# A change to a kernel

A Trainium2 kernel in raw Bass. Each change is traced through the code before it is run; then its result is given, and at the end why.

## The inputs

From the reference program:

~~~python
kernel_name = 'mk_metaformer_d2_conv_nchw128_r2_36a2cf'
~~~

The reference program's inputs, by name, type and shape:

~~~text
x: float32 [4, 64, 128, 128]
L0_conv_s_ll: float32 [64]
L0_conv_s_lh: float32 [64]
L0_conv_s_hl: float32 [64]
L0_conv_s_hh: float32 [64]
L0_conv_w1: float32 [64, 256]
L0_conv_b1: float32 [64]
L0_conv_w2: float32 [256, 64]
L0_conv_b2: float32 [256]
L0_ffn_gate_w: float32 [32, 64]
L0_ffn_gate_b: float32 [32]
L0_ffn_weight1: float32 [32, 65, 256]
L0_ffn_weight2: float32 [32, 257, 64]
L1_conv_w_ud: float32 [64, 64, 9]
L1_conv_w_du: float32 [64, 64, 9]
L1_conv_w_lr: float32 [64, 64, 9]
L1_conv_w_rl: float32 [64, 64, 9]
L1_ffn_router_w: float32 [64, 8]
L1_ffn_router_b: float32 [8]
L1_ffn_expert_w: float32 [8, 64, 64]
L1_ffn_expert_b: float32 [8, 64]
~~~

## The kernel

This version passes the check below. Parts that the changes do not touch are left out, as marked.

~~~python
import numpy as np
import concourse.bass as bass
from concourse import mybir
from contextlib import ExitStack
F32 = mybir.dt.float32
F32R = mybir.dt.float32r
BF16 = mybir.dt.bfloat16
U32 = mybir.dt.uint32
ACT = mybir.ActivationFunctionType
ALU = mybir.AluOpType
AXX = mybir.AxisListType.X
P = 128
B, C, H, W = 4, 64, 128, 128
HP, WP = H // 2, W // 2
JR = 4
N = JR * W
NG = HP // JR
CHUNKS = NG * B
# ... lines 19 to 21 left out
XBUFS = 10
# ... lines 23 to 32 left out
def wait(engine, sem, count):
    if not isinstance(count, int) or count > 0:
        engine.wait_ge(sem, count)
def settle(engine, sem):
    engine.sem_inc(sem, 1)
# ... lines 38 to 49 left out
class Chain:
    def __init__(self, engine, sem, base=0, count=0):
        self.engine, self.sem, self.base, self.count = engine, sem, base, count
    def __call__(self, instruction):
        self.count += 1
        instruction.then_inc(self.sem, 1)
        self.engine.wait_ge(self.sem, self.base + self.count)
# ... lines 57 to 61 left out
class Mem:
    def __init__(self, nc, ctx, phase):
        self.nc, self.ctx, self.phase = nc, ctx, phase
    def sb(self, name, shape, dt=F32):
        return self.ctx.enter_context(self.nc.sbuf_tensor(f"{self.phase}_{name}", shape, dt))
    def ps(self, name, shape=(P, 512), dt=F32):
        return self.ctx.enter_context(self.nc.psum_tensor(f"{self.phase}_{name}", list(shape), dt))
    def sem(self, name):
        return self.ctx.enter_context(self.nc.semaphore(f"{self.phase}_{name}"))
    def sems(self, name, n):
        return [self.sem(f"{name}{i}") for i in range(n)]
# ... lines 73 to 75 left out
        sp.dma_start(dst, src, allow_slow_non_contiguous=True).then_inc(g.mix_loaded, 16)
# ... lines 77 to 82 left out
class Views:
    def __init__(self, tensor, at):
        self.tensor, self.at = tensor, at
    def take(self, *shape, parts=P):
# ... lines 87 to 93 left out
        sizes = {c: s for c, s in zip(names, shape)}
        return v.rearrange(f"p ({' '.join(names)}) -> p {' '.join(names)}", **sizes)
def setup_block0(nc, g, a):
    with ExitStack() as ctx:
# ... lines 98 to 110 left out
        loaded, ident_ready, const_ready = m.sem("loaded"), m.sem("ident"), m.sem("const")
        turned, gate_blocks, gate_centred = m.sem("turned"), m.sem("gblk"), m.sem("gcen")
        rec_ready, rec_turned, exp_ready, chain, done = (
            m.sem("rec"), m.sem("recT"), m.sem("es"), m.sem("chain"), m.sem("done"))
# ... lines 115 to 117 left out
        with nc.Block() as block:
# ... lines 119 to 122 left out
                for h in range(2):
                    part = slice(h * C, h * C + C)
                    load(w1n[:, :, h], a["w1"].rearrange("o (j c) -> o j c", j=4))
                    load(gwn[:, h], a["gate_w"])
                    load(w2n[part, :, 0:C], a["w2"].rearrange("(j c) o -> c j o", j=4))
                    load(w2n[part, :, C:C + 1], a["b2"].rearrange("(j c o) -> c j o", j=4, o=1))
                    for j, s in enumerate(("s_ll", "s_lh", "s_hl", "s_hh")):
                        load(s4[part, j:j + 1], a[s].rearrange("(c o) -> c o", o=1))
                load(g.b1[0:C], a["b1"].rearrange("(c o) -> c o", o=1))
                for q in range(4):
                    load(g.gate_b[q * E0:q * E0 + E0, :], a["gate_b"].rearrange("(e o) -> e o", o=1))
                load(g.w2bias, a["weight2"][:, HID:HID + 1, :].rearrange("e h o -> e (h o)"))
                sp.wait_ge(loaded, 16 * NL)
            @block.gpsimd
            def _(pool):
                pool.memset(g.ident, 0.0).then_inc(ident_ready, 1)
                pool.wait_ge(ident_ready, 1)
                pool.affine_select(out=g.ident, in_=g.ident, compare_op=ALU.not_equal, fill=1.0,
                                   base=0, pattern=[[-1, P]], channel_multiplier=1).then_inc(ident_ready, 1)
            @block.vector
            def _(dve):
                link = Chain(dve, chain)
                link(dve.memset(g.J[:], 0.0))
                dve.memset(g.J[0:C, 0:C], 1.0 / C)
                dve.memset(g.J[C:P, C:P], 1.0 / C)
                dve.memset(g.eps[:, 0:1], EPS_C)
                dve.memset(g.eps[:, 1:2], EPS_T)
                dve.memset(gtb[:], 0.0)
                dve.memset(g.b1[C:P], 0.0)
                dve.memset(g.E[:, TOK:TOK + PAD], SENTINEL)
                dve.memset(sg[0:C], 1.0)
                link(dve.memset(sg[C:P], -1.0))
                dve.wait_ge(ident_ready, 2)
                dve.tensor_tensor(g.Cm[:], g.ident, g.J[:], ALU.subtract).then_inc(const_ready, 1)
                dve.wait_ge(loaded, 16 * NL)
                dve.scalar_tensor_tensor(tmp[:, 0], w2n[:, 1], sg[:], w2n[:, 0], ALU.mult, ALU.add)
                link(dve.scalar_tensor_tensor(tmp[:, 1], w2n[:, 3], sg[:], w2n[:, 2], ALU.mult, ALU.add))
                dve.tensor_tensor(tmp[:, 2], tmp[:, 0], tmp[:, 1], ALU.add)
                link(dve.tensor_tensor(tmp[:, 3], tmp[:, 0], tmp[:, 1], ALU.subtract))
                dve.tensor_scalar(g.b2c[:], tmp[:, 2:4, C], 0.5, None, ALU.mult)
                dve.tensor_scalar(bcomb[:], bcast(tmp[:, 2:4, 0:C], 2, 2), 0.5, None, ALU.mult).then_inc(rec_ready, 1)
                dve.wait_ge(turned, 1)
                for h in range(2):
                    last = dve.tensor_copy(gtb[h * C:h * C + C, h * E0:h * E0 + E0],
                                           psG[h * C:h * C + C, 0:E0])
                last.then_inc(gate_blocks, 1)
                dve.wait_ge(exp_ready, 1)
                link(dve.tensor_scalar(es[:], es[:], 0.5, None, ALU.mult))
                dve.tensor_tensor(es[:, 1:2], es[:, 1:2], sg[:], ALU.mult)
                link(dve.tensor_tensor(es[:, 3:4], es[:, 3:4], sg[:], ALU.mult))
                T = psT[:, 0:4 * C].rearrange("p (j o) -> p j o", j=4)
                dve.tensor_scalar(tmp[:, 0, 0:C], T[:, 0], es[:, 0:1], None, ALU.mult)
                link(dve.tensor_scalar(tmp[:, 1, 0:C], T[:, 2], es[:, 2:3], None, ALU.mult))
                dve.scalar_tensor_tensor(tmp[:, 2, 0:C], T[:, 1], es[:, 1:2], tmp[:, 0, 0:C], ALU.mult, ALU.add)
                link(dve.scalar_tensor_tensor(tmp[:, 3, 0:C], T[:, 3], es[:, 3:4], tmp[:, 1, 0:C],
                                              ALU.mult, ALU.add))
                dve.tensor_tensor(g.Alow[:, 0], tmp[:, 2, 0:C], tmp[:, 3, 0:C], ALU.add)
                link(dve.tensor_tensor(g.Alow[:, 1], tmp[:, 2, 0:C], tmp[:, 3, 0:C], ALU.subtract))
                dve.wait_ge(rec_turned, 1)
                link(dve.tensor_copy(g.Brec, psB[:, 0:2 * P].rearrange("p (v c) -> p v c", v=2)))
                dve.wait_ge(gate_centred, 1)
                link(dve.tensor_copy(g.Gc, psG[:, 256:256 + 2 * E0]))
            @block.scalar
            def _(act):
                act.wait_ge(loaded, 16 * NL)
                act.activation(es[:], s4[:], ACT.Exp).then_inc(exp_ready, 1)
            @block.tensor
            def _(pe):
                pe.wait_ge(ident_ready, 2)
                pe.wait_ge(loaded, 16 * NL)
                for j in range(4):
                    pe.transpose(psT[:, j * C:j * C + C], w1n[:, j].rearrange("o h c -> o (h c)"), g.ident[0:C, 0:C])
                pe.transpose(psG[:, 0:E0], gwn[:].rearrange("e h c -> e (h c)"), g.ident[0:E0, 0:E0]).then_inc(turned, 1)
                pe.wait_ge(rec_ready, 1)
                for v in range(2):
                    last = pe.transpose(psB[:, v * P:v * P + P], bcomb[:, v].rearrange("p r c -> p (r c)"), g.ident)
                last.then_inc(rec_turned, 1)
                pe.wait_ge(const_ready, 1)
                pe.wait_ge(gate_blocks, 1)
                pe.matmul(psG[:, 256:256 + 2 * E0], g.Cm[:], gtb[:], start=True, stop=True,
# ... lines 203 to 209 stand in the diff
        xc = [m.ps("xc0"), m.ps("xc1")]
        va, rec, tc, tt, lg, tv = (m.ps(n) for n in ("va", "rec", "tc", "tt", "lg", "tv"))
        xin, x1_out, tok_out = m.sems("xin", XBUFS), m.sems("x1o", XBUFS), m.sems("tko", 4)
        s = {n: m.sem(n) for n in (
# ... lines 214 to 222 stand in the diff
        tok_dst = g.x1tok.rearrange("b j w x -> b w j x")
        steps = range(CHUNKS + LAG)
        def now(c):
            return 0 <= c < CHUNKS
        def buf(c):
            return xr[c % XBUFS]
        with nc.Block() as block:
            @block.sync
            def _(sp):
# ... lines 232 to 237 stand in the diff
                                     x_src[c % B, t][:, c // B * JR:c // B * JR + JR, :]).then_inc(xin[c % XBUFS], 16)
                def load_experts(q):
                    e = slice(q * E0 // 8, (q + 1) * E0 // 8)
                    sp.dma_start(g.W1[0:C + 1, e], a["weight1"][e].rearrange("e d h -> d e h")
                                 ).then_inc(g.experts_loaded, 16)
                    for t in range(2):
                        sp.dma_start(g.W2[:, e, t, :], a["weight2"][e, t * P:t * P + P, :].rearrange(
                            "e p o -> p e o")).then_inc(g.experts_loaded, 16)
                def store_x1(c):
                    wait(sp, s["x1"], c + 1)
                    sp.dma_start(g.x1s[c:c + 1].rearrange("t p n -> p (t n)"), buf(c)).then_inc(x1_out[c % XBUFS], 16)
                def store_tokens(c):
                    wait(sp, s["tcopied"], c + 1)
                    sp.dma_start(tok_dst[c % B][:, c // B * JR:c // B * JR + JR, :],
                                 ts[c % 4].rearrange("p (j x) -> p j x", j=JR)).then_inc(tok_out[c % 4], 16)
                for c in range(AHEAD):
                    load(c)
                for sem in g.setup_sems:
                    sp.sem_clear(sem)
                for c in steps:
                    if now(c + AHEAD):
                        load(c + AHEAD)
                    if 8 <= c < 16:
                        load_experts(c - 8)
                    if now(c - 3):
                        store_x1(c - 3)
                    if now(c - 4):
                        store_tokens(c - 4)
                for u in range(XBUFS):
                    sp.wait_ge(x1_out[u], 16 * len(range(u, CHUNKS, XBUFS)))
                for u in range(4):
                    sp.wait_ge(tok_out[u], 16 * (CHUNKS // 4))
            @block.tensor
            def _(pe):
                pe.wait_ge(exact_ready, 1)
                def centre(c):
                    wait(pe, s["xparts"], c + 1)
                    wait(pe, s["normed"], c - 1)
                    pe.matmul(xc[c % 2][:], Cmr[:], xh[c % 2][:], start=True, stop=False)
                    pe.matmul(xc[c % 2][:], Cmr[:], xl[c % 2][:], start=False, stop=True).then_inc(s["centred"], 1)
                def variance(c):
                    wait(pe, s["parts"], c + 1)
                    wait(pe, s["lnv"], c)
                    pe.matmul(va[:], Jr[:], sq_hi[:], start=True, stop=False)
                    pe.matmul(va[:], Jr[:], sq_lo[:], start=False, stop=True).then_inc(s["var"], 1)
# ... lines 283 to 289 stand in the diff
                    last.then_inc(s["low"], 1)
                def gate_logits(pair):
                    wait(pe, s["x1"], 2 * pair + 2)
                    wait(pe, s["glog"], pair)
                    for half in range(2):
                        last = pe.matmul(lg[half * C:half * C + C, :], g.Gc, buf(2 * pair + half), start=True, stop=True)
                    last.then_inc(s["logits"], 2)
                def token_variance(pair, c):
                    wait(pe, s["tsquared"], 2 * pair + 2)
                    wait(pe, s["low_s"], min(c + 1, CHUNKS))
                    for half in range(2):
                        last = pe.matmul(tv[half * C:half * C + C, :], g.J[:, C - E0:C + E0], tsq[half],
# ... lines 302 to 310 stand in the diff
                        last = pe.transpose(tt[:, j * P:j * P + P], buf(c)[:, j * W:j * W + W], g.ident)
                    last.then_inc(s["tturned"], 1)
                def restore(c):
                    wait(pe, s["low_s"], c + 1)
                    wait(pe, s["x1"], c)
                    for v in range(2):
                        last = pe.matmul(rec[:, v * (N // 2):(v + 1) * (N // 2)], g.Brec[:, v], lowS[c % 2],
                                         start=True, stop=True)
                    last.then_inc(s["rec"], 1)
                for c in steps:
                    if now(c):
# ... lines 322 to 334 stand in the diff
            @block.scalar
            def _(act):
                load_ln_exp(nc, act)
                def square(c):
                    wait(act, s["centred"], c + 1)
                    wait(act, s["parts"], c - 1)
                    act.activation(sq[c % 2], xc[c % 2][:], ACT.Square).then_inc(s["squared"], 1)
                def log_of_variance(c):
                    wait(act, s["var"], c + 1)
                    wait(act, s["normed"], c - 1)
                    act.activation(rr[c % 2], va[:], ACT.Ln, bias=g.eps[:, 0:1]).then_inc(s["lnv"], 1)
                def rstd(c):
                    act.wait_ge(s["lnv"], c + 1)
                    act.activation(rr[c % 2], rr[c % 2], ACT.Exp, scale=-0.5).then_inc(s["rstd"], 1)
                def copy_low(c):
                    wait(act, s["low"], c + 1)
                    wait(act, s["rec"], c - 1)
                    act.activation(lowS[c % 2], tv[:, 0:N // 2], ACT.Identity, bias=g.b1[:]).then_inc(s["low_s"], 1)
                def token_rstd(pair):
                    wait(act, s["tvar"], 2 * pair + 2)
                    wait(act, s["glog"], pair)
                    act.activation(trs, tv[:], ACT.Ln, bias=g.eps[:, 1:2]).then_inc(s["tln"], 1)
                    act.wait_ge(s["tln"], pair + 1)
                    act.activation(trs, trs, ACT.Exp, scale=-0.5).then_inc(s["trstd"], 1)
                def token_square(c):
                    wait(act, s["tcentred"], c + 1)
                    wait(act, s["tvar"], c - 1)
                    act.activation(tsq[c % 2], tc[:], ACT.Square).then_inc(s["tsquared"], 1)
                for c in steps:
                    if now(c):
                        square(c)
                    if now(c - 1):
                        log_of_variance(c - 1)
                    if now(c - 2):
# ... lines 369 to 378 stand in the diff
                    wait(pool, s["high"], c + 1)
# ... lines 380 to 405 stand in the diff
                    last.then_inc(s["x1"], 1)
                def high_of_square(c):
                    wait(dve, s["squared"], c + 1)
                    wait(dve, s["var"], c)
                    dve.tensor_copy(sq_hi[:], sq[c % 2]).then_inc(s["high"], 1)
                def normalise(c):
                    wait(dve, s["rstd"], c + 1)
                    wait(dve, s["low"], c - 1)
                    dve.tensor_tensor(nn[c % 2], xc[c % 2][:], rr[c % 2], ALU.mult).then_inc(s["normed"], 1)
                def copy_tokens(c):
                    wait(dve, s["tturned"], c + 1)
                    wait(dve, tok_out[c % 4], c // 4 * 16)
                    dve.tensor_copy(ts[c % 4], tt[:]).then_inc(s["tcopied"], 1)
                def scale_logits(pair):
                    k, p = divmod(pair, B // 2)
                    wait(dve, s["trstd"], pair + 1)
# ... lines 422 to 438 stand in the diff
                        copy_tokens(c - 3)
def expert_choice(nc, g, a):
    with ExitStack() as ctx:
        m = Mem(nc, ctx, "ec")
        v = Views(g.X, 0)
        e2 = [v.take(TOK + PAD), v.take(TOK + PAD)]
        v = Views(g.X, g.small_at)
        gath, xcg = v.take(2, K0, C), v.take(2, K0, C)
        sqg = gath
        mx, swapm, sel64, sele = v.take(2, 8), v.take(P), v.take(2 * E0), v.take(E0, B)
        own, oth, hpc, thr = v.take(2, 17), v.take(2, 17), v.take(1), v.take(K0)
        mg, nb, zt, rz, base = v.take(2), v.take(2), v.take(2), v.take(2), v.take(2)
        oT = v.take(2, 2, 2, E0)
        v.at -= 4 * K0 * K0
        cmp1, cmp2 = v.take(2, K0, K0), v.take(2, K0, K0)
        cnt, chosen, lst, lst2, wgt = (v.take(2, K0) for _ in range(5))
        jf = v.take(2, K0)
        mean, var, pooled = v.take(2, K0), v.take(2, K0), v.take(2, C)
        pT, hT = v.take(P), v.take(2, E0 * B)
        idx = m.sb("idx", [P, 2, K0], U32)
        jdx = m.sb("jdx", [P, 2, K0], U32)
        rows = m.sb("rows", [P, 2, K0], U32)
        psw, pso, psp, psh, pst = (m.ps(n) for n in ("psw", "pso", "psp", "psh", "pst"))
        chain, swap_ready, swapped, biased, exped, packed, swapped2, rows_ready, gathered = (
            m.sem(n) for n in ("chain", "swr", "sw", "nb", "exp", "pk", "sw2", "rows", "gath"))
        indexed, vln, vexp, pooled_r, poolT, pT_r, hid_r, hT_r, out_r, oT_r, outT_r, done = (
            m.sem(n) for n in ("mi", "vln", "vexp", "pool", "poolT", "pT", "hid", "hT", "out", "oT", "outT", "dn"))
        pair_of = [g.E[:, 0:TOK], g.E[:, TOK + PAD:2 * TOK + PAD]]
        padded = [g.E[:, 0:TOK + PAD], g.E[:, TOK:2 * TOK + PAD]]
        data_of = [e2[0][:, 0:TOK], e2[1][:, PAD:TOK + PAD]]
# ... lines 469 to 475 stand in the diff
                link = Chain(dve, chain)
                link(dve.memset(g.D[:], 0.0))
                for q in range(4):
                    part = slice(q * E0, q * E0 + E0)
                    dve.memset(hpc[part], float(P * (q % 2)))
                    for p in range(2):
                        dve.memset(base[part, p:p + 1], float((2 * p + q // 2) * 2 * TOK + q % 2))
                    dve.tensor_copy(swapm[:, q * E0:q * E0 + E0], g.ident[:, (q ^ 1) * E0:(q ^ 1) * E0 + E0])
                for i in range(K0):
                    dve.memset(thr[:, i:i + 1], float(K0 - i))
                for b2 in range(2):
                    dve.tensor_tensor(sel64[:, b2 * E0:b2 * E0 + E0],
                                      g.ident[:, 2 * b2 * E0:2 * b2 * E0 + E0],
                                      g.ident[:, (2 * b2 + 1) * E0:(2 * b2 + 2) * E0], ALU.add)
                dve.tensor_copy(sele[0:E0], bcast(g.ident[0:E0, 0:E0], 2, B))
                dve.memset(pT[C:C + 1], 1.0)
                for p in range(2):
                    last = dve.max(out=mx[:, p], in_=pair_of[p])
                link(last)
                dve.tensor_copy(mg, mx[:, :, 0]).then_inc(swap_ready, 1)
                dve.wait_ge(swap_ready, 1)
                dve.wait_ge(swapped, 1)
                link(dve.tensor_tensor(mg, psw[:, 0:2], mg, ALU.max))
                link(dve.tensor_scalar(nb, mg, g.gate_b[:], -1.0, ALU.add, ALU.mult))
                dve.tensor_scalar(nb, nb, g.gate_b[:], None, ALU.add).then_inc(biased, 1)
                for p in range(2):
                    dve.max_index(out=idx[:, p], in_max=mx[:, p], in_values=pair_of[p]).then_inc(indexed, 1)
                dve.wait_ge(indexed, 2)
                dve.tensor_single_scalar(jdx[:], idx[:], 7, ALU.logical_shift_right)
                link(dve.tensor_copy(own[:, :, K0:2 * K0], idx[:]))
                link(dve.tensor_copy(jf, jdx[:]))
                for p in range(2):
                    last = dve.tensor_scalar(rows[:, p], own[:, p, K0:2 * K0], 2.0, base[:, p:p + 1],
                                             ALU.mult, ALU.add)
                last.then_inc(rows_ready, 1)
                dve.wait_ge(exped, 4)
                link(dve.scalar_tensor_tensor(jf, jf, float(P), own[:, :, K0:2 * K0], ALU.mult, ALU.add))
                dve.tensor_scalar(own[:, :, K0:2 * K0], jf, hpc, None, ALU.add).then_inc(packed, 1)
                dve.wait_ge(packed, 1)
                dve.wait_ge(swapped2, 1)
                link(dve.tensor_copy(oth, pso[:, 0:34].rearrange("p (a b) -> p a b", a=2)))
                shape = [P, 2, K0, K0]
                mine = [own[:, :, i * K0:i * K0 + K0].unsqueeze(3).to_broadcast(shape) for i in range(2)]
                them = [oth[:, :, i * K0:i * K0 + K0].unsqueeze(2).to_broadcast(shape) for i in range(2)]
                dve.tensor_tensor(cmp1, them[0], mine[0], ALU.is_equal)
                link(dve.tensor_tensor(cmp2, them[1], mine[1], ALU.is_lt))
                link(dve.tensor_tensor(cmp1, cmp1, cmp2, ALU.mult))
                link(dve.tensor_tensor(cmp2, them[0], mine[0], ALU.is_gt))
                link(dve.tensor_tensor(cmp1, cmp1, cmp2, ALU.add))
                link(dve.tensor_reduce(cnt, cmp1, AXX, ALU.add))
                dve.tensor_tensor(zt, own[:, :, 16], oth[:, :, 16], ALU.add)
                link(dve.tensor_tensor(chosen, cnt, bcast(thr, 1, 2), ALU.is_lt))
                dve.reciprocal(rz, zt)
                dve.tensor_tensor(lst, chosen, own[:, :, 0:K0], ALU.mult)
                link(dve.tensor_scalar(lst2, chosen, -SENTINEL, SENTINEL, ALU.mult, ALU.add))
                dve.tensor_tensor(wgt, lst, bcast(rz, 2, K0), ALU.mult)
                link(dve.tensor_tensor(lst2, lst2, lst, ALU.add))
                link(dve.match_replace(out=e2[0], in_to_replace=lst2[:, 0], in_values=padded[0], imm_value=0.0))
                dve.wait_ge(gathered, 16 * 2 * K0)
                link(dve.tensor_reduce(mean, gath, AXX, ALU.add))
                link(dve.tensor_scalar(mean, mean, 1.0 / C, None, ALU.mult))
                link(dve.tensor_tensor(xcg, gath, bcast(mean, 3, C), ALU.subtract))
                link(dve.tensor_tensor(sqg, xcg, xcg, ALU.mult))
                link(dve.tensor_reduce(var, sqg, AXX, ALU.add))
                dve.tensor_scalar(var, var, 1.0 / C, None, ALU.mult).then_inc(vln, 1)
                dve.wait_ge(vexp, 2)
                link(dve.tensor_tensor(wgt, wgt, var, ALU.mult))
                link(dve.tensor_tensor(xcg, xcg, bcast(wgt, 3, C), ALU.mult))
                dve.tensor_reduce(pooled, xcg.rearrange("p a k c -> p a c k"), AXX, ALU.add
                                  ).then_inc(pooled_r, 1)
                dve.wait_ge(poolT, 1)
                dve.tensor_copy(pT[0:C], psp[0:C, 0:P]).then_inc(pT_r, 1)
                link(dve.match_replace(out=e2[1], in_to_replace=lst2[:, 1], in_values=padded[1], imm_value=0.0))
                for p in range(2):
                    dve.tensor_tensor(pair_of[p], pair_of[p], data_of[p], ALU.subtract).then_inc(done, 1)
                dve.wait_ge(out_r, 1)
                src = psp[0:C, 256:256 + E0 * B].rearrange("p (e a b) -> p a b e", e=E0, a=2)
                for h in range(2):
                    last = dve.tensor_copy(oT[0:C, :, :, h], src)
                last.then_inc(oT_r, 1)
# ... lines 556 to 626 left out
def apply_and_first_scan(nc, g, a):
# ... lines 628 to 630 left out
    with ExitStack() as ctx:
        m = Mem(nc, ctx, "af")
        sq_hi, sq_lo, Jr = m.sb("sqh", [P, N], F32R), m.sb("sql", [P, N], F32R), g.Jr
# ... lines 634 to 637 left out
        s = {n: m.sem(n) for n in ("delta", "x2", "centred", "squared", "var", "lnv", "rstd", "normed")}
        s.update(zip(("hi", "full", "lo", "conv"), g.scan_sems[0][:4]))
        s.update(zip(("high", "parts"), g.setup_sems[0:2]))
        Xv = g.X[:].rearrange("p (s n) -> p s n", s=2)
        Xl = g.X[:].rearrange("p (s b j w) -> p s b j w", s=2, b=B, j=HP)
        early = [Xv[:, 1, (b + 1) * HP * WP - N:(b + 1) * HP * WP] for b in range(B)]
        late = [g.E[:, b * N:b * N + N] for b in range(B)]
        inner = slice(2, 2 + 64)
        sq_early = [Xv[:, 0, (b + 1) * HP * WP - N:(b + 1) * HP * WP] for b in range(2)]
        sq_late = [g.E[:, (B + b) * N:(B + b) * N + N] for b in range(2)]
# ... lines 648 to 656 left out
        with nc.Block() as block:
            @block.sync
            def _(sp):
                def load(k, b, buf):
                    wait(sp, x2_out[b], k * 16)
                    settle(sp, g.settled)
                    wait(sp, s["centred"], k * B + b - B + 1)
                    sp.dma_start(buf[b], g.x1s[bass.ds(k * B + b, 1)].rearrange("t p n -> p (t n)")
                                 ).then_inc(xin[b], 16)
                def body(k, buf, following):
                    for b in range(B):
                        if exists(k):
                            if b < 2:
                                load(k, b + 2, buf)
# ... lines 671 to 673 left out
                            sp.dma_start(g.x2s[bass.ds(k * B + b, 1)].rearrange("t p n -> p (t n)"),
                                         buf[b]).then_inc(x2_out[b], 16)
                for sem in g.weight_sems:
                    sp.sem_clear(sem)
# ... lines 678 to 683 left out
            def _(pe):
# ... lines 685 to 696 left out
                def delta(k, b):
                    wait(pe, s["x2"], k * B + b)
                    pe.matmul(dl[:], g.D[:, b], g.E[:, bass.ds((b // 2) * (TOK + PAD) + k * N, N)],
                              start=True, stop=True).then_inc(s["delta"], 1)
                def centre(k, b, buf):
                    wait(pe, s["x2"], k * B + b + 1)
                    wait(pe, s["normed"], k * B + b + 1 - B)
                    src = buf[b].rearrange("p (q v) -> p v q", v=2)
                    for h in range(2):
                        for v in range(2):
                            last = pe.matmul(xc[b][v * C:v * C + C, h * (N // 2):(h + 1) * (N // 2)],
                                             g.Cm[:, h * C:h * C + C], src[:, v], start=True, stop=True)
                    last.then_inc(s["centred"], 1)
# ... lines 710 to 715 left out
                def body(k, buf, following):
                    for j, n in lines(k):
# ... lines 718 to 724 left out
                        if j % 2 == 1 and exists(k):
                            centre(k, b, buf)
                run(pe, body)
            @block.scalar
            def _(act):
                load_ln_exp(nc, act)
                def body(k, buf, following):
                    for b in range(B):
# ... lines 733 to 739 left out
                        if exists(k):
                            wait(act, s["centred"], n + 1)
# ... lines 742 to 747 left out
            def _(pool):
                for n in range(CHUNKS):
# ... lines 750 to 752 left out
                    pool.tensor_tensor(sq_lo[:], sq(n), sq_hi[:].bitcast(F32), ALU.subtract).then_inc(s["parts"], 1)
            @block.vector
            def _(dve):
                def split(x, n):
                    dve.wait_ge(s["hi"], n + 1)
                    wait(dve, s["full"], n)
                    dve.tensor_tensor(g.yl[:, :, inner], x, g.yh[:, :, inner].bitcast(F32), ALU.subtract
                                      ).then_inc(s["lo"], 1)
                def scan_line(k, j, n):
# ... lines 762 to 771 left out
                    dve.scalar_tensor_tensor(g.yh[:, :, inner], conv, 0.0, x, ALU.max, ALU.add
                                             ).then_inc(s["hi"], 1)
                    dve.scalar_tensor_tensor(x, conv, 0.0, x, ALU.max, ALU.add).then_inc(s["full"], 1)
# ... lines 775 to 783 left out
                def body(k, buf, following):
                    for j, n in lines(k):
# ... lines 786 to 788 left out
                        if j % 2 == 0 and exists(k):
                            wait(dve, s["delta"], k * B + b + 1)
                            wait(dve, xin[b], k * 16 + 16)
                            dve.tensor_tensor(buf[b], dl[:], buf[b], ALU.add).then_inc(s["x2"], 1)
# ... lines 793 to 795 left out
def scan_weights(nc, g, a, passes, in_x):
    with ExitStack() as ctx:
# ... lines 798 to 812 left out
        with nc.Block() as block:
# ... lines 814 to 839 left out
            def _(dve):
                link = Chain(dve, chain)
                dve.tensor_tensor(ident[:], g.Cm[:], g.J[:], ALU.add).then_inc(idr, 1)
# ... lines 843 to 846 left out
                for n, i in enumerate(passes):
# ... lines 848 to 856 left out
                    for pi in range(2):
                        his = blocks(g.Thi[i][:], pi)
                        for (dst, t0, taps), (hi, _, _) in zip(blocks(g.Tlo[i][:], pi), his):
                            last = dve.tensor_tensor(dst, wf[n % 2][pi * C:pi * C + C, t0:t0 + 2 * taps - 1:2, :],
                                                     hi.bitcast(F32), ALU.subtract)
# ... lines 862 to 864 left out
def scan_pass(nc, g, a, i):
    vertical, reverse, turn = i < 2, i % 2 == 1, i == 1
    with ExitStack() as ctx:
        m = Mem(nc, ctx, f"s{i}")
        ps = [m.ps(f"ps{r}") for r in range(2)]
        hi_ready, full_ready, lo_ready, conv_done, turned, staged = g.scan_sems[i % 2]
# ... lines 871 to 882 left out
        with nc.Block() as block:
            if i in (1, 2):
                @block.sync
                def _(sp):
                    for sem in g.scan_sems[1 - i % 2]:
                        sp.sem_clear(sem)
# ... lines 889 to 910 left out
            def _(dve):
                def split(x, n):
                    wait(dve, full_ready, n + (1 if turn else 0))
                    dve.wait_ge(hi_ready, n + 1)
                    dve.tensor_tensor(g.yl[:, :, inner], x, g.yh[:, :, inner].bitcast(F32), ALU.subtract
                                      ).then_inc(lo_ready, 1)
                def step(n):
# ... lines 918 to 923 left out
                    dve.scalar_tensor_tensor(g.yh[:, :, inner], conv, 0.0, x, ALU.max, ALU.add
                                             ).then_inc(hi_ready, 1)
                    full = x
                    if turn:
                        full = g.ybuf[slot][:]
                        wait(dve, turned, n // 2)
                    dve.scalar_tensor_tensor(full, conv, 0.0, x, ALU.max, ALU.add
# ... lines 931 to 935 left out
                if turn:
# ... lines 937 to 940 left out
            if turn:
# ... lines 942 to 971 left out
def top2_mixture(nc, g, a, y_out):
# ... lines 973 to 975 left out
    TILES = N // P
# ... lines 977 to 980 left out
    PAIRS = CHUNKS // 2
# ... lines 982 to 984 left out
    with ExitStack() as ctx:
# ... lines 986 to 993 left out
        x2 = [[m.sb(f"x2_{u}{i}", [P, N]) for i in range(2)] for u in range(2)]
        yo = [m.sb(f"yo{i}", [P, N]) for i in range(2)]
        nS = [[m.sb(f"nS{u}{i}", [P, N]) for i in range(2)] for u in range(2)]
        nd = [[m.sb(f"nd{u}{i}", [P, 2, N]) for i in range(2)] for u in range(2)]
        Z = [m.sb(f"Z{i}", [P, 2, N]) for i in range(4)]
        xh, xl, Cmr = m.sb("xh", [P, N], F32R), m.sb("xl", [P, N], F32R), m.sb("Cmr", [P, P], F32R)
# ... lines 1000 to 1005 left out
        gT = [m.sb(f"gT{i}", [ROWS, N], F32R) for i in range(2)]
        bankA, bankB = m.ps("bankA"), m.ps("bankB")
        po = [m.ps(f"po{i}") for i in range(2)]
        pg = [m.ps(f"pg{i}", (P, 2 * N)) for i in range(2)]
        x2_in, nd_in = ([[m.sem(f"{n}{u}{i}") for i in range(2)] for u in range(2)] for n in ("x2i", "nd"))
        y_st = m.sems("yst", 2)
        s = {n: m.sem(n) for n in (
            "x3", "xhigh", "xparts", "centred", "xcs", "tiledA", "tiledB", "readA", "readB", "lnv", "rstd", "logits",
            "logits_used", "scaled", "shifted", "exp", "chosen", "weighed", "inverse", "gates",
            "turned", "gcopied", "bcast", "z", "zmm", "y")}
        chain, pool_chain, act_chain, chain0, prep_done = (
            m.sem(n) for n in ("chain", "pchain", "achain", "chain0", "prepd"))
# ... lines 1018 to 1030 left out
        def now(t):
            return 0 <= t < PAIRS
        with nc.Block() as block:
# ... lines 1034 to 1073 left out
            def _(pe):
                pe.wait_ge(prep_done, 1)
                def centre(t, i):
# ... lines 1077 to 1079 left out
                    pe.matmul(bankA[:], Cmr[:], xh[:], start=True, stop=False)
                    pe.matmul(bankA[:], Cmr[:], xl[:], start=False, stop=True).then_inc(s["centred"], 1)
# ... lines 1082 to 1093 left out
                def turn_gates(t, i, read):
                    wait(pe, s["gates"], t + 1)
                    wait(pe, s["gcopied"], 2 * t + i)
                    wait(pe, s["readB"], min(read, CHUNKS))
# ... lines 1098 to 1102 left out
                def broadcast(t, q):
# ... lines 1104 to 1107 left out
                    for h in range(2):
                        at = h * E1 + 2 * ep
                        last = pe.matmul(pg[q % 2][:, h * N:h * N + N], sel[:, at:at + 2].rearrange("p e c -> p (e c)"),
# ... lines 1111 to 1144 left out
            def _(act):
                load_ln_exp(nc, act)
                def high_part(t, i):
                    n = 2 * t + i
                    wait(act, s["x3"], n + 1)
                    wait(act, s["centred"], n)
                    act.activation(xh[:].rearrange("p (v n) -> p v n", v=2), xview(t, i), ACT.Copy
                                   ).then_inc(s["xhigh"], 1)
                def copy_centred(t, i):
                    n = 2 * t + i
                    wait(act, s["centred"], n + 1)
# ... lines 1156 to 1210 left out
            def _(pool):
                def x3(t, i):
                    wait(pool, x2_in[t % 2][i], (t // 2) * 16 + 16)
                    xv = xview(t, i).rearrange("p v (j w) -> p v j w", j=JR)
                    pool.tensor_tensor(xv, natural(x2[t % 2][i][:]), xv, ALU.add).then_inc(s["x3"], 1)
                def low_part(t, i):
                    wait(pool, s["xhigh"], 2 * t + i + 1)
                    pool.tensor_tensor(xl[:].rearrange("p (v n) -> p v n", v=2), xview(t, i),
                                       xh[:].rearrange("p (v n) -> p v n", v=2).bitcast(F32), ALU.subtract
                                       ).then_inc(s["xparts"], 1)
                def scale(t):
# ... lines 1222 to 1225 left out
                    pool.tensor_tensor(L[:], L[:], rbias[:].unsqueeze(1).to_broadcast(wide), ALU.add
                                       ).then_inc(s["scaled"], 1)
                def weigh(t):
                    link = Chain(pool, pool_chain, base=t * POOL_LINKS)
                    wait(pool, s["chosen"], t + 1)
                    link(pool.tensor_tensor(F1[:], F1[:], F2[:], ALU.add))
                    wait(pool, s["exp"], t + 1)
                    pool.tensor_tensor(F1[:], F1[:], EX[:], ALU.mult).then_inc(s["weighed"], 1)
                def split(t):
# ... lines 1235 to 1244 left out
                    link(pool.tensor_tensor(gp[u][:, :, 0:2, 0], both, none, ALU.add))
                    link(pool.tensor_tensor(gp[u][:, :, 0:2, 1], both, gp[u][:, :, 0:2, 0].bitcast(F32), ALU.subtract))
                    pool.tensor_tensor(gp[u][:, :, 2], gp[u][:, :, 1].bitcast(F32), none, ALU.add).then_inc(s["gates"], 1)
# ... lines 1248 to 1265 left out
            def _(dve):
# ... lines 1267 to 1270 left out
                link(dve.tensor_tensor(rx[:, 0:P], g.Cm[:], g.J[:], ALU.add))
                dve.tensor_copy(Cmr[:], g.Cm[:])
# ... lines 1273 to 1276 left out
                link(dve.tensor_tensor(r16[:], rx[0:ROWS, 0:G2], rx[0:ROWS, G2:2 * G2], ALU.add))
                for q in range(2, BLOCKS):
                    link(dve.tensor_tensor(r16[:], r16[:], rx[0:ROWS, q * G2:(q + 1) * G2], ALU.add))
                dve.tensor_copy(sel[0:2 * G2], bcast(r16[0:2 * G2], 2, C))
                link(dve.tensor_reduce(hmask[:], r16[:].rearrange("p (h e) -> p h e", h=2), AXX, ALU.add))
# ... lines 1282 to 1285 left out
                link(dve.tensor_tensor(bias[4 * G2:ROWS], flat[4 * G2:ROWS], bhi[4 * G2:ROWS].bitcast(F32),
                                       ALU.subtract))
# ... lines 1288 to 1297 left out
                def y_of(t, i):
# ... lines 1299 to 1301 left out
                    dve.tensor_tensor(natural(yo[i][:]), po[i][:].rearrange("p (v j w) -> p v j w", v=2, j=JR),
                                      xview(t, i).rearrange("p v (j w) -> p v j w", j=JR), ALU.add
                                      ).then_inc(s["y"], 1)
                def choose(t, n):
# ... lines 1306 to 1313 left out
                    elif n == 1:
                        before(1)
                        dve.tensor_tensor(L[:], L[:], over(m1[:]), ALU.subtract).then_inc(s["shifted"], 1)
# ... lines 1317 to 1326 left out
                    elif n == 5:
                        wait(dve, s["exp"], t + 1)
                        before(4)
                        linked(dve.scalar_tensor_tensor(L[:], F1[:], NEVER, L[:], ALU.mult, ALU.add), 5)
# ... lines 1331 to 1345 left out
                    elif n == 11:
                        wait(dve, s["weighed"], t + 1)
                        linked(dve.tensor_reduce(total[:], F1[:], AXX, ALU.add), 10)
# ... lines 1349 to 1369 left out
def metaformer_kernel(nc, a, out):
    g = Shared()
    with ExitStack() as ctx:
        m = Mem(nc, ctx, "g")
        g.x1s = nc.dram_tensor("x1s", [CHUNKS, P, N], F32).ap()
        g.x1tok = nc.dram_tensor("x1tok", [B, HP, W, P], F32).ap()
        g.x2s = nc.dram_tensor("x2s", [CHUNKS, P, N], F32).ap()
        g.Cm, g.Jr = m.sb("Cm", [P, P]), m.sb("J", [P, P], F32R)
        g.J = g.Jr[:].bitcast(F32)
        g.eps = m.sb("eps", [P, 2])
        g.b1, g.b2c, g.gate_b = m.sb("b1", [P, 1]), m.sb("b2c", [P, 2]), m.sb("gate_b", [P, 1])
        g.experts_loaded, g.settled = m.sem("experts_loaded"), m.sem("settled")
        g.wexp, g.bn = m.sb("wexp", [P, E1 // 2, C]), m.sb("bn", [12 * E1, C])
        g.rbias, g.rt, g.mix_loaded = m.sb("rbias", [P, E1]), m.sb("rt", [P, 2 * E1]), m.sem("mix_loaded")
        g.weight_sems = [m.sem(f"w_{n}") for n in ("ld", "id", "tn", "cp", "ch", "dn", "pads")]
        g.scan_sems = [[m.sem(f"{n}{r}") for n in ("hi", "full", "lo", "conv", "turned", "staged")] for r in range(2)]
        g.X = m.sb("X", [P, 2 * SLOT])
        v = Views(g.X, 0)
        g.xr = [v.take(N) for _ in range(XBUFS)]
        g.sq, g.rr, g.nn, g.tsq = ([v.take(N) for _ in range(2)] for _ in range(4))
        g.lowS = [v.take(N // 2) for _ in range(2)]
        g.ts = [v.take(N) for _ in range(4)]
        g.trs = v.take(N)
# ... lines 1393 to 1437 left out
~~~

## The check

Each version is built for the chip and then run in the instruction-level simulator with its race detector on. The run must end, and the outputs must be finite and agree with the reference within bounds. A version can fail by a data race, a semaphore race, a deadlock, NaN or inf, wrong values, a read of memory that it has not written, or a refusal by the build. The simulator fills memory that was never written with NaN and refuses most reads of bytes that still belong to an earlier tile.

## Change 1, to the kernel above

~~~diff
--- before.py
+++ after.py
@@ -203,7 +203,7 @@
                           ).then_inc(gate_centred, 1)
 def wavelet_mixer(nc, g, a):
     AHEAD = 3
-    LAG = 5
+    LAG = 6
     PAIRS = CHUNKS // 2
     with ExitStack() as ctx:
         m = Mem(nc, ctx, "wm")
@@ -214,9 +214,10 @@
             "centred", "squared", "var", "lnv", "rstd", "normed", "low", "low_s", "rec", "x1",
             "high", "parts", "xhigh", "xparts", "tcentred", "tsquared", "tturned", "tcopied", "logits", "tvar",
             "tln")}
-        s.update(zip(("trstd", "glog"), g.scan_sems[1][4:6]))
+        s.update(zip(("trstd", "glog", "x1high", "x1parts"), g.scan_sems[1][2:6]))
         exact_ready = m.sem("exact")
-        xh, xl = ([m.sb(f"{n}{i}", [P, N], F32R) for i in range(2)] for n in ("xh", "xl"))
+        xh, xl = ([m.sb(n, [P, N], F32R)] * 2 for n in ("xh", "xl"))
+        x1h, x1l = m.sb("x1h", [P, N], F32R), m.sb("x1l", [P, N], F32R)
         sq_hi, sq_lo, Jr, Cmr = m.sb("sqh", [P, N], F32R), m.sb("sql", [P, N], F32R), g.Jr, m.sb("Cmr", [P, P], F32R)
         xr, sq, rr, nn, lowS, tsq, ts, trs = g.xr, g.sq, g.rr, g.nn, g.lowS, g.tsq, g.ts, g.trs
         x_src = a["x"].rearrange("b c (j t) w -> b t c j w", t=2)
@@ -232,6 +233,7 @@
                 def load(c):
                     wait(sp, x1_out[c % XBUFS], c // XBUFS * 16)
                     wait(sp, s["tturned"], c - XBUFS + 1)
+                    wait(sp, s["x1parts"], c - XBUFS + 1)
                     wait(sp, s["logits"], (c - XBUFS) // 2 * 2 + 2)
                     for t in range(2):
                         sp.dma_start(buf(c)[t * C:t * C + C].rearrange("p (j w) -> p j w", j=JR),
@@ -283,7 +285,7 @@
                 def low(c):
                     wait(pe, s["normed"], c + 1)
                     wait(pe, s["low_s"], c)
-                    wait(pe, s["tln"], (c - 2) // 2)
+                    wait(pe, s["tln"], (c - 3) // 2)
                     nv = nn[c % 2].rearrange("p (q v) -> p v q", v=2)
                     for v in range(2):
                         last = pe.matmul(tv[v * C:v * C + C, 0:N // 2], g.Alow[:, v], nv[:, v], start=True, stop=True)
@@ -302,9 +304,10 @@
                                          start=True, stop=True)
                     last.then_inc(s["tvar"], 2)
                 def token_centre(c):
-                    wait(pe, s["x1"], c + 1)
+                    wait(pe, s["x1parts"], c + 1)
                     wait(pe, s["tsquared"], c)
-                    pe.matmul(tc[:], g.Cm[:], buf(c), start=True, stop=True).then_inc(s["tcentred"], 1)
+                    pe.matmul(tc[:], Cmr[:], x1h[:], start=True, stop=False)
+                    pe.matmul(tc[:], Cmr[:], x1l[:], start=False, stop=True).then_inc(s["tcentred"], 1)
                 def turn(c):
                     wait(pe, s["tcopied"], c)
                     for j in range(JR):
@@ -322,13 +325,14 @@
                         centre(c)
                     if now(c - 1):
                         variance(c - 1)
+                    if now(c - 4):
+                        token_centre(c - 4)
                     if now(c - 2):
                         low(c - 2)
-                    if now(c - 4) and c % 2 == 1:
-                        gate_logits((c - 4) // 2)
-                        token_variance((c - 4) // 2, c - 2)
+                    if now(c - 5) and c % 2 == 0:
+                        gate_logits((c - 5) // 2)
+                        token_variance((c - 5) // 2, c - 2)
                     if now(c - 3):
-                        token_centre(c - 3)
                         turn(c - 3)
                     if now(c - 2):
                         restore(c - 2)
@@ -369,10 +373,10 @@
                         copy_low(c - 2)
                     if now(c - 1):
                         rstd(c - 1)
-                    if now(c - 4) and c % 2 == 1:
-                        token_rstd((c - 4) // 2)
-                    if now(c - 3):
-                        token_square(c - 3)
+                    if now(c - 4):
+                        token_square(c - 4)
+                    if now(c - 5) and c % 2 == 0:
+                        token_rstd((c - 5) // 2)
             @block.gpsimd
             def _(pool):
                 def low_of_square(c):
@@ -380,26 +384,37 @@
                     pool.tensor_tensor(sq_lo[:], sq[c % 2], sq_hi[:].bitcast(F32), ALU.subtract).then_inc(s["parts"], 1)
                 def low_of_x(c):
                     wait(pool, s["xhigh"], c + 1)
-                    wait(pool, s["centred"], c - 1)
+                    wait(pool, s["centred"], c)
                     pool.tensor_tensor(xl[c % 2][:], buf(c), xh[c % 2][:].bitcast(F32), ALU.subtract
                                        ).then_inc(s["xparts"], 1)
-                for c in range(2):
-                    low_of_x(c)
+                def low_of_x1(c):
+                    wait(pool, s["x1"], c + 1)
+                    wait(pool, s["x1high"], c + 1)
+                    pool.tensor_tensor(x1l[:], buf(c), x1h[:].bitcast(F32), ALU.subtract).then_inc(s["x1parts"], 1)
+                low_of_x(0)
                 for c in steps:
+                    if now(c - 3):
+                        low_of_x1(c - 3)
                     if now(c):
                         low_of_square(c)
-                    if now(c + 2):
-                        low_of_x(c + 2)
+                    if now(c + 1):
+                        low_of_x(c + 1)
             @block.vector
             def _(dve):
                 dve.tensor_copy(Cmr[:], g.Cm[:]).then_inc(exact_ready, 1)
                 def high_of_x(c):
                     wait(dve, xin[c % XBUFS], c // XBUFS * 32 + 32)
-                    wait(dve, s["centred"], c - 1)
+                    wait(dve, s["centred"], c)
                     dve.tensor_copy(xh[c % 2][:], buf(c)).then_inc(s["xhigh"], 1)
                 def add_restored(c):
                     wait(dve, s["rec"], c + 1)
                     xv = buf(c).rearrange("p (q v) -> p v q", v=2)
+                    hv = x1h[:].rearrange("p (q v) -> p v q", v=2)
+                    wait(dve, s["tcentred"], c)
+                    for v in range(2):
+                        last = dve.scalar_tensor_tensor(hv[:, v], rec[:, v * (N // 2):(v + 1) * (N // 2)],
+                                                        g.b2c[:, v:v + 1], xv[:, v], ALU.add, ALU.add)
+                    last.then_inc(s["x1high"], 1)
                     for v in range(2):
                         last = dve.scalar_tensor_tensor(xv[:, v], rec[:, v * (N // 2):(v + 1) * (N // 2)],
                                                         g.b2c[:, v:v + 1], xv[:, v], ALU.add, ALU.add)
@@ -422,17 +437,16 @@
                     wait(dve, s["logits"], 2 * pair + 2)
                     at = p * (TOK + PAD) + k * N
                     dve.tensor_tensor(g.E[:, at:at + N], lg[:], trs, ALU.mult).then_inc(s["glog"], 1)
-                for c in range(2):
-                    high_of_x(c)
-                for c in range(CHUNKS + LAG + 1):
+                high_of_x(0)
+                for c in range(CHUNKS + LAG + 2):
                     if now(c - 3):
                         add_restored(c - 3)
                     if now(c):
                         high_of_square(c)
-                    if now(c + 2):
-                        high_of_x(c + 2)
-                    if now(c - 5) and c % 2 == 0:
-                        scale_logits((c - 5) // 2)
+                    if now(c + 1):
+                        high_of_x(c + 1)
+                    if now(c - 6) and c % 2 == 1:
+                        scale_logits((c - 6) // 2)
                     if now(c - 1):
                         normalise(c - 1)
                     if now(c - 3):
@@ -469,7 +483,7 @@
         with nc.Block() as block:
             @block.sync
             def _(sp):
-                for sem in g.scan_sems[1][4:6]:
+                for sem in g.scan_sems[1][2:6]:
                     sp.sem_clear(sem)
             @block.vector
             def _(dve):
~~~

### Trace

1. The diff, hunk by hunk.
- `LAG` goes from 5 to 6, so `steps` is range(CHUNKS+6). CHUNKS = 16·4 = 64, so c runs 0..69.
- `s` takes `trstd, glog, x1high, x1parts` from `g.scan_sems[1][2:6]` (lo, conv, turned, staged). `xh`/`xl` become one buffer each, and `x1h`/`x1l` are new.
- `load` gains a wait on `x1parts`.
- `low` waits `tln` ≥ (c-3)//2 instead of (c-2)//2.
- `token_centre` becomes two F32R matmuls on `x1h`, `x1l` with `Cmr`, at c-4, ahead of `low`. The pair work moves to even c at c-5.
- ACT: `token_square` at c-4, then `token_rstd` at even c.
- Pool: new `low_of_x1`; `low_of_x` runs one ahead.
- DVE: `add_restored` first writes `x1h` from `rec`; `high_of_x` runs one ahead; the loop reaches CHUNKS+LAG+1 = 70; `scale_logits` runs at odd c.
- expert_choice clears `scan_sems[1][2:6]`.

2. Space. xh and xl held four [P,512] 4-byte tiles. Now there are xh, xl, x1h, x1l: also four. Growth is zero.

3. Semaphore names. `[2:6]` of (hi, full, lo, conv, turned, staged) is lo, conv, turned, staged. `trstd` = lo, `glog` = conv, `x1high` = turned, `x1parts` = staged. The clear in expert_choice covers the same four. Does another phase use scan_sems[1] before the mixer? `apply_and_first_scan` uses `[0][:4]`, and pass i=1 uses row 1 later. `sp.sem_clear` at the start of expert_choice follows the mixer's Block end, as the clear of [4:6] did. Apart from that clear, the four names are not used in expert_choice. Closed.

4. `centre` on PE. It waits `xparts` ≥ c+1 and reads xh, xl. Writers: `high_of_x(c)` waits `centred` ≥ c, so centre(c-1) has finished reading. `low_of_x(c)` waits the same and `xhigh` ≥ c+1. Does `high_of_x(c)` overwrite xh while `low_of_x(c-1)` reads it? centred ≥ c implies centre(c-1) passed xparts ≥ c, so the Pool read completed. Closed.

5. Deadlock on that pair. DVE at step c runs add_restored(c-3), high_of_square(c), high_of_x(c+1). high_of_x(c+1) needs centred ≥ c+1, hence centre(c), which is first in PE's step c and needs xparts c+1 (Pool step c-1) and normed ≥ c-1, meaning normalise(c-2), done in DVE step c-1. high_of_square(c) already needs squared(c), hence centre(c). No cycle here.

6. `add_restored(c)` at DVE step c+3. It waits rec ≥ c+1 from restore(c) in PE step c+2, and `tcentred` ≥ c, i.e. token_centre(c-1), in PE step c+3. In PE step c+3 the order is centre(c+3), variance(c+2), token_centre(c-1). Centre(c+3) needs xparts(c+3) (Pool step c+2, after DVE high_of_x(c+3) at step c+2) and normed ≥ c+2, normalise(c+1) at DVE step c+2. Variance(c+2) needs parts(c+2) from Pool step c+2 and lnv ≥ c+2 from ACT step c+2 (log_of_variance(c+1)). Token_centre(c-1) needs x1parts ≥ c, Pool low_of_x1(c-1) at step c+2, after x1(c-1) at DVE step c+2, and tsquared ≥ c-1, token_square(c-2) at ACT step c+2. All precede DVE step c+3 as long as those earlier steps complete. No cycle.

7. PE step c in full, with the steady state. Restore(c-2) waits x1 ≥ c-2: add_restored(c-3) in DVE step c, first in its step, which needs token_centre(c-4), in PE step c before low. Order holds. low(c-2) waits normed ≥ c-1: normalise(c-2) at DVE step c-1. It waits low_s ≥ c-2, ACT step c-1. `turn(c-3)` waits tcopied ≥ c-3 (copy_tokens(c-4), DVE step c-1) and reads buf(c-3); its own x1 wait is not needed from token_centre(c-3) any more.

8. Does turn(c) still wait for x1? The removed place: token_centre(c-3) waited `x1` ≥ c-2 immediately before turn(c-3). Now token_centre(c-4) waits x1parts ≥ c-3, which implies x1(c-4) only. The printed `turn` begins `wait(pe, s["tcopied"], c)` then `for j in range(JR)`, transposing `buf(c)` with no `x1` wait. What other PE wait before turn(c-3) in step c implies x1 ≥ c-2? gate_logits((c-5)//2) at even c=6: pair 0, x1 ≥ 2. low(c-2): normed ≥ c-1, i.e. normalise(c-2), at DVE step c-1, after add_restored(c-4). That gives x1 ≥ c-3. tcopied ≥ c-3 is copy_tokens(c-4), DVE step c-1. low_s ≥ c-2 comes from ACT. centre(c): xparts ≥ c+1 is low_of_x(c), Pool step c-1, needing high_of_x(c) at DVE step c-1. Variance(c-1): parts(c-1). token_variance waits `tsquared` ≥ 2·pair+2 and `low_s` ≥ min(c-1, CHUNKS), where copy_low(c-2) is ACT step c.

9. ACT step c, to see if copy_low(c-2) implies x1(c-3). square(c) waits centred ≥ c+1 and parts ≥ c-1; copy_low(c-2) waits rec ≥ c-3. None needs add_restored(c-3) in DVE step c. Restore(c-2), with x1 ≥ c-2, comes after turn in PE's step. So turn(c-3) is ordered only after add_restored(c-4).

10. Numbers. c=3: turn(0) in PE step 3 waits tcopied ≥ 0, i.e. nothing. add_restored(0) is in DVE step 3 and writes buf(0) after waiting rec ≥ 1, from restore(0) in PE step 2. PE step 3 holds centre(3), variance(2), low(1), then turn(0). token_centre(-1) is absent. Variance(2) needs parts(2), DVE step 2. Low(1) needs normed ≥ 2: normalise(1), DVE step 2. Thus nothing on PE orders transpose reads of buf(0) after DVE's in-place writes of it. c=30: turn(27) against x1(27), the same gap. c=66: turn(63), same.

11. Could the opposite order be guarded, DVE waiting for turn before writing? add_restored waits rec and tcentred only. No. With four matmul groups before turn(0) and the DVE at two extra scalar_tensor_tensor passes plus two more, the read can overlap or precede the write, giving untransformed tokens. The Trainium skill states that engines synchronise only through semaphores, so this is a genuine unordered read and write of SBUF.

12. Remaining places. x1h reuse: add_restored(c) waits tcentred ≥ c, so token_centre(c-1), which implies low_of_x1(c-1). x1l: low_of_x1(c) waits x1high ≥ c+1, which carries the same. `tv` for low: tln ≥ (c-3)//2; low(7) in step 9 needs tln ≥ 2, but token_rstd(1) is at step 8, earlier; token_variance(1) at step 8 precedes it. low(5) at step 7 needs 1, from step 6. low(6) at step 8 needs 1 while pair 1 has not yet been written. Safe. tsq: token_square(c) waits tvar ≥ c-1; for c=2, step 6, tvar ≥ 1 from PE step 6. Fine.

13. Weighing. Slots, clears, the split buffers and `tv` hold. The removed `x1` wait, moved with token_centre, leaves `turn(c-3)` reading buf(c-3) unordered with add_restored(c-3), from the first trip on. A race detector would be expected to report that before any value comparison. The forecast is a data race on `xr` between the PE transpose and the DVE add.

Verdict before the run: it fails with a data race (chance of passing: 4 in 100).

### Result

The version failed with a data race.

~~~text
RaceCondition: Single-core race (core 0)
WRITE(g_X) without proper synchronization with prior op READ(g_X) which is PE instruction #29, but this WRITE is only synchronized with PE instructions through #22.
Prior Instruction I-856 :  PE Matmult out=[dt.float32@wm_tt_set:[[512, 128], [1, 128]]] in=[dt.float32@g_X_set+28688:[[32768, 128], [1, 128]], dt.float32@g_X_set:[[32768, 128], [1, 128]]] start_tensor_calc=True stop_tensor_calc=True is_transpose=True tile_size=(128, 128) tile_position=(0, 0) 
Current Instruction I-4320 : DVE TensorScalarPtr out=[dt.float32@g_X_set:[[32768, 128], [2, 256]]] in=[dt.float32@wm_rec_set:[[512, 128], [1, 256]], dt.float32@g_b2c_set:[[2, 128], [1, 1]], dt.float32@g_X_set:[[32768, 128], [2, 256]]] op0=AluOpType.add reverse0=False op1=AluOpType.add reverse1=False apply_transpose=False is_tensor_scalar_addr=False is_scalar_tensor_tensor=True is_tensor_tensor_scan=False negate_second_output=False 
~~~

## Trying a fix

Step 8 found it and step 10 counts it: I-856 is the first transpose of `turn(0)`, PE #29, reading `g_X_set`; I-4320 is the in-place DVE write of `add_restored(0)`, ordered only through PE #22. `turn` needs its own `x1` wait, because moving `token_centre` removed the inherited one.

~~~diff
--- before.py
+++ after.py
@@ -311,4 +311,5 @@
                 def turn(c):
                     wait(pe, s["tcopied"], c)
+                    wait(pe, s["x1"], c + 1)
                     for j in range(JR):
                         last = pe.transpose(tt[:, j * P:j * P + P], buf(c)[:, j * W:j * W + W], g.ident)
~~~

`turn(c - 3)` now follows the write it reads. The wait closes no cycle: `add_restored(c - 3)` needs `rec` from PE step c-1 and `tcentred` from `token_centre(c - 4)`, issued earlier in PE step c. Space and counts stay as they were. Pair timing, `tv`, `tsq` and buffer reuse recount cleanly; the remaining risk is a left-out line or the reused row of `scan_sems`. Chance of passing: 88 in 100.

The patched version passed the check.

The passing run confirms, with this one-line patch, that the repaired schedule ends without a reported race and with values within bounds; the patched version was not run on a chip. The wait cures the fault: it gives back the order that `turn` had before the change and undoes no line of it. PE's `restore(c - 2)`, next in the step, already waits for the same `x1` count.

## Why change 1 failed

Before the change, `token_centre(c - 3)` ran directly ahead of `turn(c - 3)`, and its `wait(pe, s["x1"], c + 1)` covered the transposes too. The rule comes from the Trainium skill's overview: engines run in parallel and synchronize only through semaphores. A chip could transpose tokens lacking the restored part; not run there.

The trace in hindsight. The forecast was right. Step 8 decided it, by asking what still covered `turn` once `token_centre` had moved; steps 10 and 11 confirmed both directions.

Step 7's closing remark that the `x1` wait inherited from `token_centre(c-3)` is not needed any more is false: `turn` still needs that order, as step 8 goes on to show. Step 1's "CHUNKS+LAG+1 = 70" is false: 64 + 6 + 1 is 71, the last c of `range(CHUNKS + LAG + 2)`. Step 10 also places parts(2) at "DVE step 2", but `parts` is incremented by Pool's `low_of_square(2)`, after DVE's `high_of_square(2)`. None of these slips bears on the verdict.

Step 3's claim that nothing else uses those semaphores before the mixer rested partly on left-out lines. The failing run settles the direction of the reported pair, the read preceding the write. The patched version's pass settles for the simulator the doubts in steps 3 to 7 and 12.

To carry over. When a call carrying a wait is moved or its wait is changed, list the later reads and writes on the same engine that relied on that wait, and check that each is still ordered for the same buffer and index, by a wait of its own or by an earlier wait that implies it.
